# Mixture-of-experts layer plus indexed step matmul as one hand-synchronised five-engine pipeline with split float32r products

A Trainium2 kernel in raw Bass, reviewed for correctness before it was run.

## The reference

~~~python
import numpy as np
import jax
import jax.numpy as jnp
def _softmax(x, axis=-1):
    return jax.nn.softmax(x, axis=axis)
def _gelu(x):
    return jax.nn.gelu(x, approximate=True)
def _silu(x):
    return jax.nn.silu(x)
def _sigmoid(x):
    return jax.nn.sigmoid(x)
def _layernorm(x, axis=-1, eps=1e-05):
    m = jnp.mean(x, axis=axis, keepdims=True)
    v = jnp.var(x, axis=axis, keepdims=True)
    return (x - m) / jnp.sqrt(v + eps)
def _scatter_add(tgt, idx, src, axis=0):
    return tgt.at[idx].add(src)
def _segment_sum(src, seg, n):
    return jax.ops.segment_sum(src, seg, n)
kernel_name = 'mk_cond_resid_d2_seqx_r8_de8ce0'
def setup_inputs(seed: int=0):
    np.random.seed(seed)
    _w = jnp.asarray
    def _rec_inputs():
        import jax
        import jax.numpy as jnp
        _rk = jax.random.key(seed)
        x = -0.0005207 + 1.001 * jax.random.normal(jax.random.fold_in(_rk, 1), (16, 128, 128), jnp.float32)
        _lenS = 128 - jax.random.randint(jax.random.fold_in(_rk, 7), (16,), 0, max(1, 128 // 4) + 1, jnp.int32)
        _lenS2 = 128 - jax.random.randint(jax.random.fold_in(_rk, 8), (16,), 0, max(1, 128 // 4) + 1, jnp.int32)
        fside_Bx8_0 = jax.random.uniform(jax.random.fold_in(_rk, 11), (16, 8), jnp.float32, 0.0, 0.556406)
        condB_sharedgateprob = jax.random.uniform(jax.random.fold_in(_rk, 12), (16,), jnp.float32, 0.0, 0.794948)
        itok_B_1_98 = jax.random.randint(jax.random.fold_in(_rk, 13), (16,), 1, 99, jnp.int32)
        return (x, fside_Bx8_0, condB_sharedgateprob, itok_B_1_98)
    x, fside_Bx8_0, condB_sharedgateprob, itok_B_1_98 = _rec_inputs()
    def _L0_cond_setup():
        import jax, jax.numpy as jnp
        import numpy as np
        E, B, S, D, F = (8, 2, 128, 128, 512)
        key = jax.random.key(seed)
        ks = jax.random.split(key, 9)
        sc_d = 1.0 / np.sqrt(D)
        sc_f = 1.0 / np.sqrt(F)
        hidden_states = jax.random.normal(ks[0], (B, S, D), dtype=jnp.float32)
        gating_probs = jax.nn.softmax(jax.random.normal(ks[1], (B, E), dtype=jnp.float32), axis=-1)
        shared_gate_prob = jax.nn.sigmoid(jax.random.normal(ks[2], (B, 1), dtype=jnp.float32))
        Wg = jax.random.normal(ks[3], (E, D, F), dtype=jnp.float32) * sc_d
        Wu = jax.random.normal(ks[4], (E, D, F), dtype=jnp.float32) * sc_d
        Wd = jax.random.normal(ks[5], (E, F, D), dtype=jnp.float32) * sc_f
        Sg = jax.random.normal(ks[6], (D, F), dtype=jnp.float32) * sc_d
        Su = jax.random.normal(ks[7], (D, F), dtype=jnp.float32) * sc_d
        Sd = jax.random.normal(ks[8], (F, D), dtype=jnp.float32) * sc_f
        return {'hidden_states': hidden_states, 'gating_probs': gating_probs, 'shared_gate_prob': shared_gate_prob, 'Wg': Wg, 'Wu': Wu, 'Wd': Wd, 'Sg': Sg, 'Su': Su, 'Sd': Sd}
    _L0_cond_all = _L0_cond_setup()
    _L0_cond_in = {k: v for k, v in _L0_cond_all.items() if k in ('Wg', 'Wu', 'Wd', 'Sg', 'Su', 'Sd')}
    del _L0_cond_all
    def _L1_cond_setup():
        import jax, jax.numpy as jnp
        import numpy as np
        B = 128
        D = 128
        K = 100
        key = jax.random.key(seed)
        kx, kt, ks = jax.random.split(key, 3)
        x = jax.random.normal(kx, (B, D, D), dtype=jnp.float32)
        T = jax.random.normal(kt, (K, D, D), dtype=jnp.float32)
        fwd_steps = jax.random.randint(ks, (B,), 1, K + 1, dtype=jnp.int64)
        return {'x': x, 'fwd_steps': fwd_steps, 'T': T}
    _L1_cond_all = _L1_cond_setup()
    _L1_cond_in = {k: v for k, v in _L1_cond_all.items() if k in ('T',)}
    del _L1_cond_all
    return {'x': x, 'fside_Bx8_0': fside_Bx8_0, 'condB_sharedgateprob': condB_sharedgateprob, 'itok_B_1_98': itok_B_1_98, 'L0_cond_Wg': _L0_cond_in['Wg'], 'L0_cond_Wu': _L0_cond_in['Wu'], 'L0_cond_Wd': _L0_cond_in['Wd'], 'L0_cond_Sg': _L0_cond_in['Sg'], 'L0_cond_Su': _L0_cond_in['Su'], 'L0_cond_Sd': _L0_cond_in['Sd'], 'L1_cond_T': _L1_cond_in['T']}
def reference(x, fside_Bx8_0, condB_sharedgateprob, itok_B_1_98, L0_cond_Wg, L0_cond_Wu, L0_cond_Wd, L0_cond_Sg, L0_cond_Su, L0_cond_Sd, L1_cond_T):
    import jax
    import jax.numpy as jnp
    def _L0_cond_ref(hidden_states, gating_probs, shared_gate_prob, Wg, Wu, Wd, Sg, Su, Sd):
        import jax, jax.numpy as jnp
        import numpy as np
        E, B, S, D, F = (8, 2, 128, 128, 512)
        h = hidden_states
        g = jnp.einsum('bsd,edf->ebsf', h, Wg)
        u = jnp.einsum('bsd,edf->ebsf', h, Wu)
        expert_outs = jnp.einsum('ebsf,efd->ebsd', jax.nn.silu(g) * u, Wd)
        expert_output = jnp.einsum('be,ebsd->bsd', gating_probs, expert_outs)
        shared = jnp.einsum('bsf,fd->bsd', jax.nn.silu(h @ Sg) * (h @ Su), Sd)
        sg = shared_gate_prob[:, :, None]
        return (1.0 - sg) * expert_output + sg * shared
    def _L1_cond_ref(x, fwd_steps, T):
        import jax, jax.numpy as jnp
        import numpy as np
        B = 128
        D = 128
        K = 100
        Tb = T[fwd_steps - 1]
        return jnp.einsum('bij,bjk->bik', Tb, x)
    x = x + _L0_cond_ref(x, fside_Bx8_0, condB_sharedgateprob[:, None], L0_cond_Wg, L0_cond_Wu, L0_cond_Wd, L0_cond_Sg, L0_cond_Su, L0_cond_Sd)
    x = x + _L1_cond_ref(x, itok_B_1_98, L1_cond_T)
    return x
_drawn_inputs = setup_inputs
def setup_inputs(seed=0):
    import zlib
    import numpy as np
    out = dict(_drawn_inputs(seed))
    spreads = {}
    factors = {}
    for name, (base, spread) in spreads.items():
        noise = np.random.default_rng([zlib.crc32(name.encode()), seed]).standard_normal(out[name].shape)
        drawn = base * np.exp(spread * noise) if base else spread * noise
        out[name] = jnp.asarray(drawn.astype(out[name].dtype))
    for name, factor in factors.items():
        out[name] = (out[name] * factor).astype(out[name].dtype)
    return out
~~~

## The kernel

A first version; none has passed the check yet.

The kernel runs both layers in one raw pipeline. Expert weights stream through two SBUF slots, and every expert product is three float32r matmuls of high and low parts. The tail of the routed loop overlaps with transposing the selected T matrices through the gate banks, adding the identity so that the residual comes free. The shared expert, the transposes back, the step matmul and the stores are then interleaved tile by tile. Counting semaphores order the engines, and the loop variables appear directly in the wait values.

~~~python
from contextlib import ExitStack
import concourse.bass as bass
from concourse import mybir
P = 128
F32 = mybir.dt.float32
F32R = mybir.dt.float32r
ALU = mybir.AluOpType
ACT = mybir.ActivationFunctionType
def moe_then_step_kernel(
    nc: bass.Bass,
    x: bass.AP,
    route: bass.AP,
    share: bass.AP,
    step: bass.AP,
    Wg: bass.AP,
    Wu: bass.AP,
    Wd: bass.AP,
    Sg: bass.AP,
    Su: bass.AP,
    Sd: bass.AP,
    T: bass.AP,
    out: bass.AP,
):
    B, S, D = x.shape
    E, _, F = Wg.shape
    K = T.shape[0]
    assert S == P and D == P
    NC = F // P
    BT = 4
    NT = B // BT
    W = BT * S
    U = NT * NC
    N_ROUTED = E * U
    N = N_ROUTED + U
    HR = 4
    LAG = 2
    assert NC == 4 and NT == 4 and E % 2 == 0
    with ExitStack() as ctx:
        def sb(name, shape, dt=F32):
            return ctx.enter_context(nc.sbuf_tensor(name, shape, dt))
        def sem(name):
            return ctx.enter_context(nc.semaphore(name))
        x_nat = sb("x_nat", [P, B, D])
        x_hi = sb("x_hi", [P, NT, W], F32R)
        x_lo = sb("x_lo", [P, NT, W], F32R)
        w_raw = sb("w_raw", [P, 2, NC, 3, P])
        w_hi = sb("w_hi", [P, 2, NC, 3, P], F32R)
        w_lo = sb("w_lo", [P, 2, NC, 3, P], F32R)
        silu_g = sb("silu_g", [P, 2, W])
        h_hi = sb("h_hi", [P, HR, W], F32R)
        h_lo = sb("h_lo", [P, HR, W], F32R)
        scaled = sb("scaled", [P, 2, W])
        acc = sb("acc", [P, NT, W])
        yT = sb("yT", [P, NT, W])
        y = sb("y", [P, B, D])
        res = sb("res", [P, B, D])
        T_nat = sb("T_nat", [P, B, P])
        T_plus = sb("T_plus", [P, B, P])
        ident = sb("ident", [P, P])
        route_b = sb("route_b", [P, B, E])
        share_b = sb("share_b", [P, B])
        rest_b = sb("rest_b", [P, B])
        coef = sb("coef", [P, (E + 1) * B])
        g_bank = [ctx.enter_context(nc.psum_tensor(f"g_bank{i}", [P, W], F32)) for i in range(2)]
        u_bank = [ctx.enter_context(nc.psum_tensor(f"u_bank{i}", [P, W], F32)) for i in range(HR)]
        o_bank = [ctx.enter_context(nc.psum_tensor(f"o_bank{i}", [P, W], F32)) for i in range(2)]
        x_in = [sem(f"x_in{t}") for t in range(NT)]
        w0_in = [sem(f"w0_in{c}") for c in range(NC)]
        w_in = [sem(f"w_in{s}") for s in range(2)]
        c_in = sem("c_in")
        T_in = sem("T_in")
        ident_done = sem("ident_done")
        coef_step = sem("coef_step")
        x_turned = sem("x_turned")
        x_rounded = sem("x_rounded")
        w_hi_done = sem("w_hi_done")
        w_ready = sem("w_ready")
        g_done = sem("g_done")
        g_read = sem("g_read")
        u_done = sem("u_done")
        h_done = sem("h_done")
        h_rounded = sem("h_rounded")
        split_done = sem("split_done")
        o_done = sem("o_done")
        scaled_done = sem("scaled_done")
        acc_done = sem("acc_done")
        T_done = sem("T_done")
        yT_done = sem("yT_done")
        y_turned = sem("y_turned")
        y_done = sem("y_done")
        r_done = sem("r_done")
        res_done = sem("res_done")
        stored = sem("stored")
        parts = [(t * BT, BT) for t in range(NT - 1)] + [((NT - 1) * BT + b, 1) for b in range(BT)]
        last_part = len(parts) - 1
        parts_of = [[i for i, (b, _) in enumerate(parts) if b // BT == t] for t in range(NT)]
        def part_bank(i):
            b, nb = parts[i]
            return o_bank[(b // BT) % 2] if nb == BT else u_bank[b % BT]
        FIRST_TURN = N_ROUTED + LAG
        def turned_before(n):
            return min(max(n - FIRST_TURN + 1, 0), NT) if isinstance(n, int) else 0
        def turn_fill(t):
            return FIRST_TURN + 2 * t
        STEP_AT = [N_ROUTED + NC * t + 9 for t in range(NT - 1)]
        block = ctx.enter_context(nc.Block())
        @block.sync
        def _(sp):
            def load_tile(t):
                sp.dma_start(x_nat[:, t * BT:(t + 1) * BT, :],
                             x[t * BT:(t + 1) * BT, :, :].rearrange("b s d -> s b d")).then_inc(x_in[t], 16)
            def load_expert(slot, gate, up, down):
                sp.dma_start(w_raw[:, slot, :, 0, :], gate.rearrange("p (c f) -> p c f", c=NC)).then_inc(w_in[slot], 16)
                sp.dma_start(w_raw[:, slot, :, 1, :], up.rearrange("p (c f) -> p c f", c=NC)).then_inc(w_in[slot], 16)
                sp.dma_start(w_raw[:, slot, :, 2, :], down.rearrange("(c p) d -> p c d", p=P)).then_inc(w_in[slot], 16)
            def of_pair(w, pair, slot):
                pairs = w.rearrange("(i s) p f -> i s p f", s=2)
                return pairs[bass.ds(pair, 1), slot, :, :].rearrange("i p f -> (i p) f")
            load_tile(0)
            for c in range(NC):
                f = slice(c * P, (c + 1) * P)
                sp.dma_start(w_raw[:, 0, c, 0, :], Wg[0, :, f]).then_inc(w0_in[c], 16)
                sp.dma_start(w_raw[:, 0, c, 1, :], Wu[0, :, f]).then_inc(w0_in[c], 16)
                sp.dma_start(w_raw[:, 0, c, 2, :], Wd[0, f, :]).then_inc(w0_in[c], 16)
                if c < NT - 1:
                    load_tile(c + 1)
            load_expert(1, Wg[1, :, :], Wu[1, :, :], Wd[1, :, :])
            with sp.Fori(0, B) as b:
                which = sp.value_load(step[bass.ds(b, 1)].rearrange("(a n) -> a n", a=1), min_val=1, max_val=K)
                sp.dma_start(T_nat[:, bass.ds(b, 1), :],
                             T[bass.ds(which - 1, 1), :, :].rearrange("a i j -> i a j")).then_inc(T_in, 16)
            with sp.Fori(1, E // 2) as pair:
                for slot in range(2):
                    sp.wait_ge(w_ready, 2 * NC * pair + NC * (slot - 1))
                    load_expert(slot, of_pair(Wg, pair, slot), of_pair(Wu, pair, slot), of_pair(Wd, pair, slot))
            sp.wait_ge(w_ready, NC * (E - 1))
            load_expert(0, Sg[:, :], Su[:, :], Sd[:, :])
            for i, (b, nb) in enumerate(parts):
                sp.wait_ge(res_done, i + 1)
                sp.dma_start(out[b:b + nb, :, :].rearrange("b s d -> s b d"), res[:, b:b + nb, :]).then_inc(stored, 16)
            sp.wait_ge(stored, 16 * len(parts))
        @block.gpsimd
        def _(pool):
            pool.dma_start(route_b[:, :, :], route.rearrange("(a b) e -> a b e", a=1).to_broadcast([P, B, E])).then_inc(c_in, 16)
            pool.dma_start(share_b[:, :], share.rearrange("(a b) -> a b", a=1).to_broadcast([P, B])).then_inc(c_in, 16)
            nc.gpsimd.memset(ident[:, :], 0.0).then_inc(ident_done, 1)
            pool.wait_ge(ident_done, 1)
            nc.gpsimd.affine_select(out=ident[:, :], in_=ident[:, :], compare_op=ALU.not_equal, fill=1.0, base=0,
                                    pattern=[[-1, P]], channel_multiplier=1).then_inc(ident_done, 1)
            def split_chunk(slot, c, count):
                nc.gpsimd.tensor_copy(w_hi[:, slot, c, :, :], w_raw[:, slot, c, :, :]).then_inc(w_hi_done, 1)
                pool.wait_ge(w_hi_done, count + 1)
                nc.gpsimd.tensor_tensor(w_lo[:, slot, c, :, :], w_raw[:, slot, c, :, :],
                                        w_hi[:, slot, c, :, :].bitcast(F32), ALU.subtract).then_inc(w_ready, 1)
            for c in range(NC):
                pool.wait_ge(w0_in[c], 48)
                split_chunk(0, c, c)
            nc.gpsimd.memset(acc[:, 0:NT // 2, :], 0.0).then_inc(acc_done, 1)
            nc.gpsimd.memset(acc[:, NT // 2:NT, :], 0.0).then_inc(acc_done, 1)
            pool.wait_ge(c_in, 32)
            nc.gpsimd.tensor_scalar(rest_b[:, :], share_b[:, :], -1.0, 1.0, ALU.mult, ALU.add).then_inc(coef_step, 1)
            nc.gpsimd.tensor_copy(coef[:, E * B:(E + 1) * B], share_b[:, :]).then_inc(coef_step, 1)
            pool.wait_ge(coef_step, 2)
            nc.gpsimd.tensor_tensor(coef[:, 0:E * B].rearrange("p (e b) -> p b e", b=B), route_b[:, :, :],
                                    rest_b[:, :].unsqueeze(2).to_broadcast([P, B, E]), ALU.mult).then_inc(coef_step, 1)
            with pool.Fori(0, E, 2) as e:
                for par in range(2):
                    slot = (par + 1) % 2
                    pool.wait_ge(w_in[slot], 24 * e + 48)
                    for t in range(NT):
                        split_chunk(slot, t, NC * (e + par + 1) + t)
                        pool.wait_ge(scaled_done, NT * (e + par) + t + 1)
                        pool.wait_ge(acc_done, NT * (e + par) + t + 2)
                        nc.gpsimd.tensor_tensor(acc[:, t, :], acc[:, t, :], scaled[:, t % 2, :], ALU.add).then_inc(acc_done, 1)
            for t in range(NT):
                pool.wait_ge(g_read, turn_fill(t) + 1)
                turned = T_plus[:, t * BT:(t + 1) * BT, :]
                nc.gpsimd.tensor_tensor(turned, turned, ident[:, :].unsqueeze(1).to_broadcast([P, BT, P]),
                                        ALU.add).then_inc(T_done, 1)
        @block.scalar
        def _(act):
            def silu(n, k, turned):
                act.wait_ge(g_done, n + turned + 1)
                nc.scalar.activation(silu_g[:, k % 2, :], g_bank[(k + turned) % 2][:, :], ACT.Silu).then_inc(g_read, 1)
            def round_h(n, k):
                act.wait_ge(h_done, n + 1)
                nc.scalar.activation(h_hi[:, k % HR, :], u_bank[k % HR][:, :], ACT.Copy).then_inc(h_rounded, 1)
            def copy_result(i):
                b, nb = parts[i]
                act.wait_ge(r_done, i + 1)
                nc.scalar.activation(res[:, b:b + nb, :], part_bank(i)[:, 0:nb * D].rearrange("p (b d) -> p b d", b=nb),
                                     ACT.Copy).then_inc(res_done, 1)
            for t in range(NT):
                act.wait_ge(x_turned, t + 1)
                nc.scalar.activation(x_hi[:, t, :], u_bank[t][:, :], ACT.Copy).then_inc(x_rounded, 1)
            silu(0, 0, 0)
            with act.Fori(0, N_ROUTED, U) as n0:
                for k in range(1, U + 1):
                    silu(n0 + k, k, 0)
                    round_h(n0 + k - 1, k - 1)
            for n in range(N_ROUTED + 1, N + LAG):
                if n - FIRST_TURN in range(NT):
                    t = n - FIRST_TURN
                    act.wait_ge(g_done, turn_fill(t) + 1)
                    nc.scalar.activation(T_plus[:, t * BT:(t + 1) * BT, :],
                                         g_bank[turn_fill(t) % 2][:, :].rearrange("p (b i) -> p b i", b=BT),
                                         ACT.Copy).then_inc(g_read, 1)
                if n < N:
                    silu(n, n, turned_before(n))
                if n - 1 < N:
                    round_h(n - 1, n - 1)
                for t in range(NT - 1):
                    if n == STEP_AT[t]:
                        copy_result(t)
            for i in range(NT - 1, len(parts)):
                copy_result(i)
        @block.vector
        def _(dve):
            def make_h(n, k):
                dve.wait_ge(g_read, n + turned_before(n) + 1)
                dve.wait_ge(u_done, n + 1)
                nc.vector.tensor_tensor(u_bank[k % HR][:, :], u_bank[k % HR][:, :], silu_g[:, k % 2, :],
                                        ALU.mult).then_inc(h_done, 1)
            def split_h(n, k):
                dve.wait_ge(h_rounded, n + 1)
                nc.vector.tensor_tensor(h_lo[:, k % HR, :], u_bank[k % HR][:, :], h_hi[:, k % HR, :].bitcast(F32),
                                        ALU.subtract).then_inc(split_done, 1)
            def scale_group(m0, t):
                dve.wait_ge(o_done, m0 + t + 1)
                dve.wait_ge(acc_done, m0 + t + 1)
                nc.vector.tensor_tensor(scaled[:, t % 2, :].rearrange("p (b s) -> p b s", b=BT),
                                        o_bank[t % 2][:, :].rearrange("p (b s) -> p b s", b=BT),
                                        coef[:, bass.ds(m0 * BT + t * BT, BT)].unsqueeze(2).to_broadcast([P, BT, S]),
                                        ALU.mult).then_inc(scaled_done, 1)
            def add_shared(b):
                t, j = divmod(b, BT)
                s = slice(j * S, (j + 1) * S)
                nc.vector.scalar_tensor_tensor(out=yT[:, t, s], in0=o_bank[t % 2][:, s], scalar=coef[:, E * B + b:E * B + b + 1],
                                               in1=acc[:, t, s], op0=ALU.mult, op1=ALU.add).then_inc(yT_done, 1)
            def add_x(i):
                b, nb = parts[i]
                dve.wait_ge(y_turned, i + 1)
                nc.vector.tensor_tensor(y[:, b:b + nb, :], part_bank(i)[:, 0:nb * D].rearrange("p (b d) -> p b d", b=nb),
                                        x_nat[:, b:b + nb, :], ALU.add).then_inc(y_done, 1)
            for t in range(NT):
                dve.wait_ge(x_rounded, t + 1)
                nc.vector.tensor_tensor(x_lo[:, t, :], u_bank[t][:, :], x_hi[:, t, :].bitcast(F32),
                                        ALU.subtract).then_inc(split_done, 1)
            make_h(0, 0)
            make_h(1, 1)
            split_h(0, 0)
            make_h(2, 2)
            split_h(1, 1)
            dve.wait_ge(coef_step, 3)
            with dve.Fori(0, E * NT, NT) as m0:
                for k in range(3, U + 3):
                    if k in range(NC + LAG, U + 3, NC):
                        scale_group(m0, (k - NC - LAG) // NC)
                    make_h(m0 * NC + k, k)
                    split_h(m0 * NC + k - 1, k - 1)
            for n in range(N_ROUTED + 3, N + 1):
                for t in range(NT - 1):
                    if n == STEP_AT[t] - 1:
                        add_x(t)
                    if n == STEP_AT[t] - 3:
                        dve.wait_ge(o_done, E * NT + t + 1)
                        dve.wait_ge(acc_done, 2 + E * NT)
                        for b in range(t * BT, (t + 1) * BT):
                            add_shared(b)
                if n < N:
                    make_h(n, n)
                split_h(n - 1, n - 1)
            for t in range(NT - 1):
                if STEP_AT[t] - 1 > N:
                    add_x(t)
            dve.wait_ge(o_done, E * NT + NT)
            for j in range(BT):
                add_shared((NT - 1) * BT + j)
                if j:
                    add_x(NT - 2 + j)
            add_x(len(parts) - 1)
        @block.tensor
        def _(pe):
            def product(bank, w, x_h, x_l, start, stop):
                nc.tensor.matmul(bank, w_hi[:, w[0], w[1], w[2], :], x_h, start=start, stop=False)
                nc.tensor.matmul(bank, w_hi[:, w[0], w[1], w[2], :], x_l, start=False, stop=False)
                return nc.tensor.matmul(bank, w_lo[:, w[0], w[1], w[2], :], x_h, start=False, stop=stop)
            def turn_x(t):
                pe.wait_ge(x_in[t], 16)
                for j in range(BT):
                    last = nc.tensor.transpose(u_bank[t][:, j * S:(j + 1) * S], x_nat[:, t * BT + j, :], ident[:, :])
                last.then_inc(x_turned, 1)
            def project_g(n, k, e, turned):
                t, c = k % U // NC, k % NC
                if not (isinstance(n, int) and n < 2):
                    pe.wait_ge(g_read, n + turned - 1)
                if t == 0:
                    pe.wait_ge(w_ready, e * NC + c + 1)
                product(g_bank[(k + turned) % 2][:, :], (k // U % 2, c, 0), x_hi[:, t, :], x_lo[:, t, :],
                        True, True).then_inc(g_done, 1)
            def project_u(n, k):
                t, c = k % U // NC, k % NC
                pe.wait_ge(split_done, n + 1)
                product(u_bank[k % HR][:, :], (k // U % 2, c, 1), x_hi[:, t, :], x_lo[:, t, :],
                        True, True).then_inc(u_done, 1)
            def project_down(n, k):
                t, c = k % U // NC, k % NC
                pe.wait_ge(split_done, NT + n + 1)
                last = product(o_bank[t % 2][:, :], (k // U % 2, c, 2), h_hi[:, k % HR, :], h_lo[:, k % HR, :],
                               c == 0, c == NC - 1)
                if c == NC - 1:
                    last.then_inc(o_done, 1)
            def turn_y(i):
                b, nb = parts[i]
                pe.wait_ge(yT_done, b + nb)
                for j in range(nb):
                    t, s = (b + j) // BT, ((b + j) % BT) * S
                    last = nc.tensor.transpose(part_bank(i)[:, j * D:(j + 1) * D], yT[:, t, s:s + S], ident[:, :])
                last.then_inc(y_turned, 1)
            def step_y(i):
                b, nb = parts[i]
                pe.wait_ge(y_done, i + 1)
                for j in range(nb):
                    last = nc.tensor.matmul(part_bank(i)[:, j * D:(j + 1) * D], T_plus[:, b + j, :], y[:, b + j, :],
                                            start=True, stop=True)
                last.then_inc(r_done, 1)
            pe.wait_ge(ident_done, 2)
            turn_x(0)
            pe.wait_ge(split_done, 1)
            project_g(0, 0, 0, 0)
            turn_x(1)
            project_u(0, 0)
            turn_x(2)
            project_g(1, 1, 0, 0)
            turn_x(3)
            project_u(1, 1)
            with pe.Fori(0, N_ROUTED // U, 2) as e:
                for k in range(LAG, 2 * U + LAG):
                    project_g(e * U + k, k, e + k // U, 0)
                    project_u(e * U + k, k)
                    project_down(e * U + k - LAG, k - LAG)
            pe.wait_ge(T_in, 16 * B)
            for n in range(N_ROUTED + LAG, N + LAG):
                if n - FIRST_TURN in range(NT):
                    t = n - FIRST_TURN
                    pe.wait_ge(g_read, turn_fill(t) - 1)
                    for j in range(BT):
                        last = nc.tensor.transpose(g_bank[turn_fill(t) % 2][:, j * P:(j + 1) * P], T_nat[:, t * BT + j, :],
                                                   ident[:, :])
                    last.then_inc(g_done, 1)
                for t in range(NT - 1):
                    if n == STEP_AT[t] - 2:
                        turn_y(t)
                    if n == STEP_AT[t]:
                        if t == 0:
                            pe.wait_ge(T_done, NT)
                        step_y(t)
                if n < N:
                    project_g(n, n, E, turned_before(n))
                    project_u(n, n)
                m = (n - LAG - N_ROUTED) // NC
                if (n - LAG) % NC == 0 and m >= 2:
                    pe.wait_ge(res_done, m - 1)
                project_down(n - LAG, n - LAG)
            for j in range(BT):
                turn_y(NT - 1 + j)
                if j:
                    step_y(NT - 2 + j)
            step_y(len(parts) - 1)
_INS = ["x", "fside_Bx8_0", "condB_sharedgateprob", "itok_B_1_98", "L0_cond_Wg", "L0_cond_Wu", "L0_cond_Wd",
        "L0_cond_Sg", "L0_cond_Su", "L0_cond_Sd", "L1_cond_T"]
def kernel(**inputs):
    import numpy as _np
    import concourse.bacc as _bacc
    from concourse import mybir as _mybir
    from concourse.bass_utils import run_bass_kernel_spmd as _run
    nc = _bacc.Bacc("TRN2", target_bir_lowering=False, num_devices=1)
    arrays, args = {}, []
    for name in _INS:
        a = _np.ascontiguousarray(inputs[name])
        arrays[f"in_{name}"] = a
        args.append(nc.dram_tensor(f"in_{name}", a.shape, _mybir.dt.from_np(a.dtype), kind="ExternalInput").ap())
    args.append(nc.dram_tensor("out_y", inputs["x"].shape, _mybir.dt.float32, kind="ExternalOutput").ap())
    moe_then_step_kernel(nc, *args)
    r = _run(nc, [arrays], core_ids=[0])
    return r.results[0]["out_y"]
~~~

## The check

The check is the build for the chip, then a run in the instruction-level simulator with its race detector on. The run must end, and the outputs must be finite and agree with the reference within bounds. The ways it can end:

A. it passes
B. a data race: two accesses to the same memory (SBUF, PSUM or DRAM) that nothing orders, a PSUM bank conflict among them
C. a semaphore race: a wait that different increments can meet, or an increment or clear that is not ordered with a wait and can change what the wait sees
D. deadlock or hang: instructions wait on each other for ever, whether the build finds the cycle, the simulator stops, or the run times out
E. NaN or inf turns up in an output or on the way
F. wrong values: finite, but they differ from the reference by more than the check allows
G. a read of memory that was never written or still holds another tile's data, or an access out of bounds
H. the build refuses the kernel: no space, an operand or instruction that the hardware rules do not allow, or a check of the builder such as low-precision accumulation
I. the chip stops the program with an error

## The review, before the run

Constants: NC=4, NT=4, U=16, N_ROUTED=128, N=144, LAG=2, FIRST_TURN=130, STEP_AT=[137, 141, 145].

**Gate banks and `silu_g` (least trusted).** The T transposes share `g_bank`, `g_done` and `g_read` with the gate products.
- Fills 0..129 are g(0)..g(129). Fill 130 is turn 0, fill 131 is g(130), fill 132 is turn 1, fill 133 is g(131).
- ScalarE's fully unrolled tail starts at n=129. At n=130 it first copies into `T_plus`, which takes `g_read` to 131. Only then does it run `silu(130, 130, 1)`, which takes it to 132.
- TensorE's loop ends at n = 96+33 = 129, so its n=130 is a Python int and uses `turned_before(130)` = 1. Both engines agree.
- VectorE's loop is `dve.Fori(0, E * NT, NT)` with `for k in range(3, U + 3)`. Its last trip has m0=28, k=18, so n = 112+18 = 130, which is already FIRST_TURN.
- There n is a loop expression, and `turned_before` returns 0 through `if isinstance(n, int) else 0`. So `make_h(130)` waits for `g_read` ≥ 131 where it needs 132. The `T_plus` copy meets that wait.

The other wait in `make_h(130)` is `u_done` ≥ 131. It proves only that TensorE finished `project_u(130)`. TensorE waits for `g_read` ≥ 130 before `project_g(130)`, so it carries no knowledge of silu(130).

Nothing therefore orders ScalarE's write of `silu_g[:, 0, :]` at n=130 before VectorE's read of it. VectorE may read silu(128) or a half-written tile. From n=131 the ints are right: 131+2+1 = 134, and silu(131) is fill 133.

**`silu_g` reuse.** silu(n) follows `round_h(n-2)` in ScalarE order, and that waits for make_h(n-2). Safe.

**`u_bank`.** `project_u(n)` waits for `split_done` ≥ n+1. That is x tile n for n<4, then split_h(n-4). Safe.

**`h_hi`, `h_lo`.** Rewriting slot n%4 follows `u_done` n+1, and TensorE issues down(n-4) before project_u(n). Safe.

**`o_bank`.** Group m starts after split_h(4m), and scale_group(m-2) precedes make_h(4m-2). The shared groups m=2,3 wait for `res_done` 1 and 2. Safe.

**`scaled`, `acc`.** Group m waits for `acc_done` ≥ m+1, which includes add m-2. The adds wait for m+2. Safe.

**Weights.** `w_in` reaches 192 per slot, matching 24·6+48. Reloads wait for `w_ready` 4, 8, …, 28. The split into a slot at t=0 follows `scaled_done` ≥ 4(e+par), so all downs of the previous tenant have finished. Pool's high-to-low dependency has its own wait on `w_hi_done`.

**Semaphore producers.** Each compute semaphore has one incrementing engine. Each DMA semaphore is waited at the full total issued on it so far (for example 48, 32, 256) with no later load already in flight. No ambiguous wait found.

**Deadlock.** The tail chain was followed: add_shared at VectorE n=134, turn_y at TensorE 135, add_x at 136, step_y and copy_result at 137, then down(136) at TensorE 138. It advances, as do the chains for t=1, t=2 and the last four parts. All 7 parts are stored.

**Layout and numerics.** coef index m0·4+4t equals 16e+4t, matching `p (e b)`. `T_plus` holds T transposed plus I as the stationary operand, giving T@y + y. The three-term split keeps near-fp32 accuracy.

**Space and operands.** The eight PSUM tensors are one 2 KiB bank each, matching the PSUM page's eight banks. SBUF totals under 150 KiB per partition. GpSimd touches only SBUF. Each VectorE instruction has at most one PSUM tensor input. All float32r operands are written as float32r. Residual build risk lies in the dynamic `value_load` and the `bass.ds` forms.

**Uninitialised reads.** None found: `acc`, `ident`, `coef` and `T_plus` are written first, with waits.

The under-counted wait may give right numbers by timing luck, since silu(130) and project_u(130) start at about the same moment. The race detector judges ordering.

Chances: A 5%, B 82%, C 2%, D 2%, E 1%, F 3%, G 1%, H 4%, I 0%.

Forecast: B

## The result

The version failed with a data race.

~~~text
RaceCondition: Single-core race (core 0)
READ(silu_g) without proper synchronization with prior op WRITE(silu_g) which is Activation instruction #265, but this READ is only synchronized with Activation instructions through #264.
Prior Instruction I-415 : ACT Activation wait:S[g_done]>=132 out=[dt.float32@silu_g_set:[[1024, 128], [1, 512]]] in=[dt.float32@g_bank1_set:[[512, 128], [1, 512]], 0, 1, 0] func=ActivationFunctionType.Silu  update:S[g_read]++1
Current Instruction I-670 : DVE TensorTensor wait:S[u_done]>=R[DVE_tmp_666] out=[dt.float32@u_bank2_set:[[512, 128], [1, 512]]] in=[dt.float32@u_bank2_set:[[512, 128], [1, 512]], dt.float32@silu_g_set:[[1024, 128], [1, 512]]] op=AluOpType.mult  update:S[h_done]++1
~~~

## The repair

A later version passed the same check. Against the failing version:

~~~diff
--- before.py
+++ after.py
@@ -97,7 +97,7 @@
         def part_bank(i):
             b, nb = parts[i]
             return o_bank[(b // BT) % 2] if nb == BT else u_bank[b % BT]
-        FIRST_TURN = N_ROUTED + LAG
+        FIRST_TURN = N_ROUTED + LAG + 1
         def turned_before(n):
             return min(max(n - FIRST_TURN + 1, 0), NT) if isinstance(n, int) else 0
         def turn_fill(t):
@@ -166,12 +166,16 @@
             with pool.Fori(0, E, 2) as e:
                 for par in range(2):
                     slot = (par + 1) % 2
-                    pool.wait_ge(w_in[slot], 24 * e + 48)
                     for t in range(NT):
-                        split_chunk(slot, t, NC * (e + par + 1) + t)
-                        pool.wait_ge(scaled_done, NT * (e + par) + t + 1)
-                        pool.wait_ge(acc_done, NT * (e + par) + t + 2)
+                        group = NT * (e + par) + t
+                        if t == 0:
+                            pool.wait_ge(w_in[slot], 24 * e + 48)
+                        pool.wait_ge(acc_done, group + 2)
+                        pool.wait_ge(scaled_done, group + 1)
                         nc.gpsimd.tensor_tensor(acc[:, t, :], acc[:, t, :], scaled[:, t % 2, :], ALU.add).then_inc(acc_done, 1)
+                        if t < 2:
+                            for c in (2 * t, 2 * t + 1):
+                                split_chunk(slot, c, NC * (e + par + 1) + c)
             for t in range(NT):
                 pool.wait_ge(g_read, turn_fill(t) + 1)
                 turned = T_plus[:, t * BT:(t + 1) * BT, :]
~~~

## Which parts matter

Each of these was run through the same check:

- only the part of the repair at lines 100 to 100 (from `FIRST_TURN = N_ROUTED + LAG`) of the failing version: passed the check
- only the part of the repair at lines 169 to 175 (from `pool.wait_ge(w_in[slot], 24 * e + 48)`) of the failing version: failed with a data race, as before

## Why

**The lines.** VectorE's multiply waits through `dve.wait_ge(g_read, n + turned_before(n) + 1)`. The correction term comes from `return min(max(n - FIRST_TURN + 1, 0), NT) if isinstance(n, int) else 0`. It is therefore 0 for every trip inside a hardware loop, whatever n is. That is right only if every loop ends before the first T transpose is put among the gate fills. `FIRST_TURN = N_ROUTED + LAG` is 130, and the loops end at different places:

- ScalarE's loop reaches n = 112 + 16 = 128.
- TensorE's loop reaches n = 6·16 + 33 = 129.
- VectorE's loop, `with dve.Fori(0, E * NT, NT) as m0:` with k up to 18, reaches n = 28·4 + 18 = 130.

Only VectorE treats 130 as a loop expression.

**The arithmetic.** ScalarE raises `g_read` once for each gate fill it reads. silu(0) to silu(129) give 130. At n = 130 its unrolled tail first copies turn 0 into `T_plus`, which gives 131. Then it runs silu(130), which gives 132. VectorE should wait for 132 and waits for 131.

**The tool's message.** ScalarE's activations can be counted from the start. Four `x_hi` copies, silu(0) and 256 loop instructions make 261. silu(129) is 262, round_h(128) is 263, the `T_plus` copy is 264 and silu(130) is 265. The tool names exactly "Activation instruction #265" and "only synchronized with Activation instructions through #264".

The other fields agree. silu(130) waits for `g_done` ≥ 130 + 1 + 1 = 132 and reads bank (130 + 1) % 2 = 1, matching `g_bank1`. The reader writes `u_bank2`, since 18 % 4 = 2. Its wait on `u_done` is held in a register, as in a loop.

That second wait does not help. `u_done` ≥ 131 shows that TensorE finished project_u(130). TensorE had waited only for `g_read` ≥ 130 before project_g(130).

**The repair.** `FIRST_TURN = N_ROUTED + LAG + 1` moves the first turn to n = 131, where VectorE's unrolled tail `for n in range(N_ROUTED + 3, N + 1):` begins. turned_before(130) is now 0 on all three engines. Fill 130 is g(130), turn 0 is fill 131, and g(131) is fill 132. VectorE's wait for 131 at n = 130 is then met by silu(130) itself. At n = 131 it waits for 133, which is silu(131).

`turn_fill` is computed from `FIRST_TURN`, so the bank choices and Pool's waits move with it. This cures the fault, because the missing edge now exists; it does not merely quiet the checker. The run of that line alone passed.

The change in Pool's loop regroups the weight splits around the accumulator adds. It does not touch `g_read` or `silu_g`. Alone it failed as before, so it has no part in the cure.

**Not settled.** The runs do not show which values VectorE would have read, because the failing run printed the race report and no outputs. Keeping turn 0 at n = 130 and unrolling VectorE's last trip so that n is an int should also work; not run.

## On a chip

It could do harm on a chip: by the code no semaphore holds VectorE's read of `silu_g[:, 0, :]` behind silu(130), so it could multiply by silu(128) or by a half-written tile and spoil one shared-expert chunk of batches 0 to 3. The Trainium skill's architecture overview ("The Big Picture") says that engines run independently unless a semaphore joins them and that unsynchronised access to the same memory is a real hazard. Whether timing would hide it on a given run is not shown.

## The review in hindsight

The review was right on both the letter and the place. The deciding step was to compute the last n of each engine's hardware loop and compare it with `FIRST_TURN`: "n = 112+18 = 130, which is already FIRST_TURN". It then read what the helper returns for a loop expression and found a wait of 131 where 132 was needed.

It also closed the natural way out by checking whether the companion wait on `u_done` brings the ordering along. It showed that TensorE itself had waited only for `g_read` ≥ 130. The tool's pair, instruction 265 against a synchronisation through 264, is the same off-by-one.

One remark is not settled by any run: that silu(130) and project_u(130) "start at about the same moment". By the code both follow project_g(130), but ScalarE also has to finish the `T_plus` copy before silu(130), and no run gives the times. The forecast did not depend on it.

## What to carry to other kernels

When a second kind of work is slipped into a counted stream, every wait on that counter for a later increment must count the inserted ones, on every engine. Compute the last index of each engine's hardware loop, because software-pipelined loops can end at different indices, and compare it with the first shifted step. A helper that returns the unshifted default for a loop variable is correct only while no loop that calls it reaches that step. A count met by an increment issued before the wanted write does not order that write.
